# A change to a kernel

A Trainium2 kernel in Tile for eight cores. Each change is traced through the code before it is run; then its result is given, and at the end why.

## The inputs

From the reference program:

~~~python
kernel_name = 'mk_flamingo_gated_d1_seqx_r8_8a1ce5'
~~~

The reference program's inputs, by name, type and shape, before any split over the cores:

~~~text
x: bfloat16 [128, 64, 128]
ctx_1024: bfloat16 [128, 64, 128]
g_xattn: bfloat16 [1]
g_ffn: bfloat16 [1]
L0_xattn_Wq: bfloat16 [128, 128]
L0_xattn_Wk: bfloat16 [128, 128]
L0_xattn_Wv: bfloat16 [128, 128]
L0_xattn_Wp: bfloat16 [128, 128]
L0_xattn_bp: bfloat16 [128]
L0_ffn_gate_kernel: bfloat16 [128, 8]
L0_ffn_w0_kernel: bfloat16 [8, 128, 256]
L0_ffn_w1_kernel: bfloat16 [8, 128, 256]
L0_ffn_wo_kernel: bfloat16 [8, 256, 128]
~~~

## The kernel

This version passes the check below.

~~~python
import numpy as np
import ml_dtypes
from concourse import mybir
F32 = mybir.dt.float32
BF16 = mybir.dt.bfloat16
AF = mybir.ActivationFunctionType
OP = mybir.AluOpType
AX = mybir.AxisListType
NE = 8
def input_shard_spec():
    eight = ("core_a", "core_b", "hbm")
    return {"x": (eight, None, None), "ctx_1024": (eight, None, None)}
def _consts():
    pos = np.arange(64, dtype=np.float64)
    theta = 1.0 / 10000.0 ** (2.0 * np.arange(64) / 128.0)
    ang = pos[:, None] * theta[None, :]
    c = np.repeat(np.cos(ang), 2, axis=1)
    s = np.repeat(np.sin(ang), 2, axis=1)
    s[:, 0::2] *= -1.0
    feat = np.stack([c.T, s.T], axis=1).reshape(128, 128)
    tok = np.tile(np.stack([c, s], axis=1).reshape(64, 256), (2, 1))
    mask = np.zeros((128, 4, 64))
    for p in range(128):
        mask[p, (p % 32) // 8, :] = 1.0
    mask = np.ascontiguousarray(mask.reshape(128, 256).astype(ml_dtypes.bfloat16)).view(np.float32)
    f32 = np.concatenate([mask, feat, tok], axis=1).astype(np.float32)
    sel = np.zeros((128, 8, 128))
    for n in range(8):
        sel[n, n, :] = 1.0
    eye = np.eye(128)
    cen = (eye - 1.0 / 128.0).astype(ml_dtypes.bfloat16)
    return eye.astype(ml_dtypes.bfloat16), cen, sel.reshape(128, 1024).astype(ml_dtypes.bfloat16), f32
BIAS = (18500, 14700, 3000, 900)
ABIAS = (5900, 1500, 5100, 5800)
PBIAS = (27000, -900, 2700, 24600)
VBIAS = (10400, 2500, 3600, 2800)
WARM = 1.6
FILL = 0.0
RATE = 1.0
OWED = 200
CREDIT = 600
FILL_TO = 8000
KP = (0, 1, 2)
VP = (0, 1, 2, 3)
PB = {(0, 3), (0, 4), (0, 6), (0, 7), (1, 1), (1, 2), (1, 3), (2, 1), (2, 4), (2, 5), (2, 6), (3, 3)}
ENGINES = ("PE", "ACT", "DVE", "POOL", "SP")
LIMIT = {"s": 3, "a": 2, "b": 2, "o": 1, "gl": 4, "prod": 4, "xs": 3, "h1s": 3}
SAB = ("s", "a", "b")
class _Plan:
    def __init__(self):
        self.ops, self.writer, self.readers, self.kind, self.release = [], {}, {}, {}, {}
        self.bias, self.now_bias, self.warm, self.cols = [], 0, WARM, []
    def val(self, name, *kinds):
        self.kind[name] = kinds
    def at(self, name, t):
        self.release[name] = t
    def op(self, engines, fn, r=(), w=(), lat=0, heavy=0, cols=None):
        self.bias.append(self.now_bias)
        k = len(self.ops)
        engines = dict(engines)
        self.cols.append(cols if cols is not None else 1.2 * engines.get("PE", 0))
        if self.warm and "PE" in engines:
            engines["PE"] = int(engines["PE"] / self.warm)
        self.ops.append((engines, fn, tuple(r), tuple(w), lat, heavy))
        for n in r:
            self.readers.setdefault(n, []).append(k)
        for n in w:
            self.writer.setdefault(n, []).append(k)
    @staticmethod
    def gap(a, b):
        if a == b:
            return 0 if a == "PE" else 60
        return 205 if a == "PE" else 155
    def run(self, noise=None):
        n = len(self.ops)
        preds = [set() for _ in range(n)]
        for k, (_, _, r, w, _, _) in enumerate(self.ops):
            for name in r:
                preds[k].update(p for p in self.writer.get(name, ()) if p != k)
        succ = [[] for _ in range(n)]
        for k in range(n):
            for p in preds[k]:
                succ[p].append(k)
        cost = [max(o[5], min(o[0].values())) for o in self.ops]
        rank = [None] * n
        order, seen = [], [len(p) for p in preds]
        stack = [k for k in range(n) if not seen[k]]
        while stack:
            k = stack.pop()
            order.append(k)
            for j in succ[k]:
                seen[j] -= 1
                if not seen[j]:
                    stack.append(j)
        assert len(order) == n, [self.ops[k][2:4] for k in range(n) if seen[k]]
        for k in reversed(order):
            rank[k] = cost[k] + self.ops[k][4] + max([rank[j] + 150 for j in succ[k]], default=0)
        rank = [x + b for x, b in zip(rank, self.bias)]
        free = {e: 0 for e in ENGINES}
        used = {k: 0 for k in LIMIT}
        end, eng, done = [None] * n, [None] * n, []
        left = {name: len(v) for name, v in self.readers.items()}
        live, frees = set(), []
        wait = [len(p) for p in preds]
        ready = []
        def arrive(k):
            t = max([self.release.get(x, 0) for x in self.ops[k][2]], default=0)
            ready.append((k, t))
        for k in range(n):
            if not wait[k]:
                arrive(k)
        now, starts = 0, []
        while len(done) < n:
            for f in [f for f in frees if f[0] <= now]:
                used[f[1]] -= 1
                frees.remove(f)
            nxt, pick = None, None
            for k, rel in ready:
                engines, _, r, w, _, _ = self.ops[k]
                new, need, blocked = [], {}, False
                for x in w:
                    if x in self.kind and x not in live:
                        c = next((c for c in self.kind[x] if used[c] + need.get(c, 0) < LIMIT[c]), None)
                        blocked |= c is None
                        need[c] = need.get(c, 0) + 1
                        new.append((x, c))
                best = None
                for e, c in engines.items():
                    t = rel
                    for p in preds[k]:
                        t = max(t, end[p] + self.ops[p][4] + self.gap(eng[p], e))
                    fin = max(t, free[e], now) + c
                    if best is None or fin < best[0]:
                        best = (fin, e, c, max(t, free[e]))
                _, e, c, t = best
                if t <= now and not blocked:
                    key = (rank[k], -c)
                    if pick is None or key > pick[0]:
                        pick = (key, k, e, c, new)
                elif t > now and (nxt is None or t < nxt):
                    nxt = t
            if pick is None:
                later = [f[0] for f in frees]
                cand = [t for t in later + [nxt] if t is not None]
                assert cand, ("stuck", now, used, [x for x in live if left[x]], [self.ops[k][2:4] for k, _ in ready])
                now = min(cand)
                continue
            _, k, e, cost_, new = pick
            ready = [x for x in ready if x[0] != k]
            for x, c in new:
                live.add(x)
                used[c] += 1
                self.kind[x] = (c,)
            end[k], eng[k], free[e] = now + cost_, e, now + cost_
            starts.append((now, k, e))
            done.append(k)
            for x in self.ops[k][2]:
                left[x] -= 1
                if not left[x] and x in self.kind:
                    frees.append((end[k] + 150, self.kind[x][0]))
            for j in succ[k]:
                wait[j] -= 1
                if not wait[j]:
                    arrive(j)
        self.makespan = max(end)
        return starts
    def emit(self, starts, filler, until):
        last, owed = 0, 0.0
        for t, k, e in starts:
            if e == "PE" and t < until:
                owed += RATE * (t - last)
                n = max(0, int((t - last) / 66 + FILL) if t > 6000 else int((t - last - 60) / 130))
                n = max(n, int((owed - OWED) / 128)) if t > 6000 else n
                filler(n)
                owed -= 128 * n
            self.ops[k][1](e)
            if e == "PE":
                c = self.ops[k][0][e]
                owed = max(owed + RATE * c - self.cols[k], -CREDIT)
                last = t + c
def kernel(tc, ins, outs):
    nc = tc.nc
    out = outs[0]
    eye_np, cen_np, sel_np, f32_np = _consts()
    c_eye = nc.inline_tensor(eye_np, name="c_eye")
    c_cen = nc.inline_tensor(cen_np, name="c_cen")
    c_sel = nc.inline_tensor(sel_np, name="c_sel")
    c_f32 = nc.inline_tensor(f32_np, name="c_f32")
    NF = f32_np.shape[1]
    xv = ins["x"][:, :, :].flatten_outer_dims().rearrange("(h g p i) e -> h p g (i e)", h=2, g=2, i=2)
    cv = ins["ctx_1024"][:, :, :].flatten_outer_dims().rearrange("(h g p i) e -> h p g (i e)", h=2, g=2, i=2)
    with (
        tc.sbuf_pool(name="const", bufs=1) as cp,
        tc.sbuf_pool(name="act", bufs=1) as ap_,
        tc.sbuf_pool(name="work", bufs=4) as wk,
        tc.psum_pool(name="ps_s", bufs=3) as pss,
        tc.psum_pool(name="ps_a", bufs=2) as psa,
        tc.psum_pool(name="ps_b", bufs=2) as psb,
        tc.psum_pool(name="ps_o", bufs=1) as pso,
    ):
        x_in = [cp.tile([128, 4, 128], BF16, name=f"x_in{h}") for h in range(2)]
        ctx_in = [cp.tile([128, 4, 128], BF16, name=f"ctx_in{h}") for h in range(2)]
        ident = cp.tile([128, 128], BF16, name="ident")
        cen = cp.tile([128, 128], BF16, name="cen")
        sel8 = cp.tile([128, 8, 128], BF16, name="sel8")
        cf = cp.tile([128, NF], F32, name="cf")
        wload = [cp.tile([128, 128], BF16, name=f"wload{i}") for i in range(4)]
        gsc = cp.tile([128, 2], BF16, name="gsc")
        bpl = cp.tile([1, 128], BF16, name="bpl")
        gate = cp.tile([128, 8], BF16, name="gate")
        w0 = cp.tile([128, 8, 256], BF16, name="w0")
        w1 = cp.tile([128, 8, 256], BF16, name="w1")
        wo = cp.tile([128, 8, 2, 128], BF16, name="wo")
        gi = lambda t: t[:].rearrange("p (g i) e -> p g (i e)", i=2)
        nc.sync.dma_start(out=gi(x_in[0]), in_=xv[0])
        nc.scalar.dma_start(out=gi(ctx_in[0]), in_=cv[0])
        nc.sync.dma_start(out=ident[:], in_=c_eye[:, :])
        nc.scalar.dma_start(out=wload[1][:], in_=ins["L0_xattn_Wk"][:, :])
        nc.sync.dma_start(out=wload[0][:], in_=ins["L0_xattn_Wq"][:, :])
        nc.scalar.dma_start(out=cf[:, 0:256], in_=c_f32[:, 0:256])
        nc.sync.dma_start(out=wload[2][:], in_=ins["L0_xattn_Wv"][:, :])
        nc.scalar.preload_act_table_set("exp_and_others")
        nc.sync.dma_start(out=cf[:, 256:512], in_=c_f32[:, 256:512])
        nc.sync.dma_start(out=gi(ctx_in[1]), in_=cv[1])
        nc.sync.dma_start(out=gi(x_in[1]), in_=xv[1])
        nc.sync.dma_start(out=gsc[:, 0:1], in_=ins["g_xattn"][:].unsqueeze(0).to_broadcast([128, 1]))
        nc.sync.dma_start(out=gsc[:, 1:2], in_=ins["g_ffn"][:].unsqueeze(0).to_broadcast([128, 1]))
        nc.sync.dma_start(out=wload[3][:], in_=ins["L0_xattn_Wp"][:, :])
        nc.sync.dma_start(out=gate[:], in_=ins["L0_ffn_gate_kernel"][:, :])
        nc.sync.dma_start(out=cen[:], in_=c_cen[:, :])
        nc.sync.dma_start(out=bpl[:], in_=ins["L0_xattn_bp"][:].unsqueeze(0))
        nc.sync.dma_start(out=sel8[:].rearrange("p n m -> p (n m)"), in_=c_sel[:, :])
        nc.sync.dma_start(out=w0[:], in_=ins["L0_ffn_w0_kernel"][:, :, :].rearrange("n e h -> e n h"))
        nc.sync.dma_start(out=w1[:], in_=ins["L0_ffn_w1_kernel"][:, :, :].rearrange("n e h -> e n h"))
        nc.sync.dma_start(
            out=wo[:].rearrange("p n c e -> p n (c e)"),
            in_=ins["L0_ffn_wo_kernel"][:, :, :].rearrange("n (p c) e -> p n (c e)", c=2))
        msk = cf[:, 0:128].bitcast(BF16).rearrange("p (m q) -> p m q", m=4)
        ctab = cf[:, 128:256].rearrange("p (s q) -> p s q", s=2)
        vtab = cf[:, 256:512]
        ones1 = cp.tile([2, 128], BF16, name="ones1")
        mhalf = cp.tile([128, 4], F32, name="mhalf")
        vflat = [ap_.tile([128, 576], BF16, name=f"vblk{h}") for h in range(4)]
        vblk = [v[:].rearrange("p (a b c d) -> p a b c d", a=2, b=16, c=2) for v in vflat]
        th = cp.tile([128, 2], F32, name="th")
        thh = cp.tile([128, 1], F32, name="thh")
        Q4 = range(4)
        qt = lambda nm, shp, dt: [ap_.tile(shp, dt, name=f"{nm}{q}") for q in Q4]
        xT = qt("xT", [128, 256], BF16)
        xn = qt("xn", [128, 2, 128], BF16)
        xnT = qt("xnT", [128, 2, 128], BF16)
        qT = qt("qT", [128, 256], BF16)
        ctxT = qt("ctxT", [128, 256], BF16)
        kk = qt("kk", [128, 2, 256], BF16)
        vv = qt("vv", [128, 2, 2, 128], BF16)
        vvs = qt("vvs", [128, 2, 2, 128], BF16)
        kks = qt("kks", [128, 2, 256], BF16)
        qexp = qt("qexp", [128, 4, 4, 64], BF16)
        kT = qt("kT", [128, 256], BF16)
        pts = [[ap_.tile([128, 2, 2, 4, 64], BF16, name=f"pt{q}_{g}") for g in range(2)] for q in Q4]
        rec_all = ap_.tile([128, 4, 16, 2], F32, name="rec")
        rec = [rec_all[:, q] for q in Q4]
        okay = [ap_.tile([128, 128], BF16, name=f"okay{i}") for i in range(2)]
        onec = cp.tile([128, 1], BF16, name="onec")
        cnt = ap_.tile([1, 1], F32, name="cnt")
        bad = ap_.tile([1, 1], mybir.dt.int32, name="bad")
        attn = qt("attn", [128, 2, 128], BF16)
        aT = qt("aT", [128, 256], BF16)
        x1 = qt("x1", [128, 2, 128], F32)
        x2 = qt("x2", [128, 2, 128], BF16)
        x2T = qt("x2T", [128, 256], BF16)
        wTr = qt("wTr", [128, 256], BF16)
        wB = qt("wB", [128, 8, 256], BF16)
        res = qt("res", [128, 2, 128], BF16)
        every = qt("every", [128, 8, 256], BF16)
        st1, st2 = qt("st1", [128, 2, 6], F32), qt("st2", [128, 2, 6], F32)
        mv1, mv2 = qt("mv1", [128, 2, 2], F32), qt("mv2", [128, 2, 2], F32)
        ve1, ve2 = qt("ve1", [128, 2], F32), qt("ve2", [128, 2], F32)
        rs1, rs2 = qt("rs1", [128, 2], F32), qt("rs2", [128, 2], F32)
        top, ss = qt("top", [128, 2, 8], F32), qt("ss", [128, 2, 1], F32)
        uu, sel, tt = qt("uu", [128, 2, 8], F32), qt("sel", [128, 2, 8], F32), qt("tt", [128, 2, 8], F32)
        ww = qt("ww", [128, 2, 128], BF16)
        wd = [nc.dram_tensor(f"wd{q}", [8, 256], BF16) for q in Q4]
        wall = [cp.tile([128, 128], BF16, name=f"wall{i}") for i in range(3)]
        wallv = cp.tile([128, 256], BF16, name="wallv")
        gcc = cp.tile([128, 2, 8], BF16, name="gcc")
        gc_f = cp.tile([128, 8], F32, name="gc_f")
        wpg_f = cp.tile([128, 8], F32, name="wpg_f")
        wpr = cp.tile([128, 136], BF16, name="wpr")
        wpg_lo = cp.tile([128, 8], BF16, name="wpg_lo")
        idg = cp.tile([128, 136], BF16, name="idg")
        bpr = cp.tile([2, 136], BF16, name="bpr")
        bps = cp.tile([1, 128], BF16, name="bps")
        bpc = cp.tile([128, 2], BF16, name="bpc")
        bg = cp.tile([2, 8], F32, name="bg")
        plan = _Plan()
        EN_ = {"DVE": nc.vector, "POOL": nc.gpsimd}
        op, val, at = plan.op, plan.val, plan.at
        T = {}
        pools = {"s": pss, "a": psa, "b": psb, "o": pso}
        def bank(name, shape, dt):
            if name not in T:
                (k,) = plan.kind[name]
                T[name] = pools[k].tile(shape, dt, name=k)
            return T[name]
        def work(name, shape, dt):
            if name not in T:
                T[name] = wk.tile(shape, dt, name=plan.kind[name][0])
            return T[name]
        def copy(e, out, in_):
            if e == "ACT":
                return nc.scalar.copy(out, in_)
            return nc.vector.tensor_copy(out=out, in_=in_)
        def vset(q):
            nc.vector.memset(vflat[q][:].bitcast(F32), 0.0)
            for b in range(2):
                nc.vector.memset(vblk[q][64 * b : 64 * b + 64, :, :, b, 8:9], 1.0)
        sw = lambda a: a.rearrange("p (m t) -> p m t", t=2)
        xt = lambda src, q: [src[q // 2][:, 2 * (q % 2) + i, :] for i in range(2)]
        def transp(name, srcs):
            p = bank(name, [128, 2, 128], BF16)
            for i, s in enumerate(srcs):
                nc.tensor.transpose(p[0 : s.free_size(), i, :], s, ident[:])
        def wtr(i):
            nc.tensor.transpose(bank(f"ptw{i}", [128, 2, 128], BF16)[:, 0, :], wload[i][:], ident[:])
        for nm, t in (("inx01", 11020), ("ident", 11700), ("ctx01", 11600), ("Wk", 12050), ("Wq", 12300), ("cfa", 12800),
                      ("Wv", 13000), ("cfb", 13600), ("ctx23", 14000), ("inx23", 14400), ("g", 14800), ("Wp", 15300),
                      ("gate", 15600), ("cen", 16100), ("bpl", 16300), ("sel8", 16700), ("w0", 18600), ("w1", 20200), ("wo", 21800)):
            at(nm, t - 8700)
        xs_ = {0: "inx01", 1: "inx01", 2: "inx23", 3: "inx23"}
        cs_ = {0: "ctx01", 1: "ctx01", 2: "ctx23", 3: "ctx23"}
        for q in Q4:
            op({"DVE": 350}, lambda e, q=q: vset(q), w=[f"vset{q}"])
        def ev(name, n):
            return {"ACT": int(51 + 0.833 * n), "DVE": int(66 + 0.52 * n)}
        val("ptw0", "s", "a", "b"), val("ptw1", "s", "a", "b"), val("ptw2", "s", "a", "b"), val("ptw3", "s", "a", "b")
        op({"PE": 107}, lambda e: wtr(1), r=["Wk", "ident"], w=["ptw1"])
        def f(e):
            p = T["ptw1"][:, 0, :]
            copy(e, wall[1][:], p)
            for t in range(2):
                copy(e, sw(wall[2][:])[:, :, t], sw(p)[:, :, 1 - t])
        op({"ACT": 370, "DVE": 393}, f, r=["ptw1"], w=["wallk"])
        op({"PE": 107}, lambda e: wtr(0), r=["Wq", "ident"], w=["ptw0"])
        op(ev("", 128), lambda e: copy(e, wall[0][:], T["ptw0"][:, 0, :]), r=["ptw0"], w=["wallq"])
        op({"PE": 107}, lambda e: wtr(2), r=["Wv", "ident"], w=["ptw2"])
        def f(e):
            p = T["ptw2"][:, 0, :]
            copy(e, wallv[:, 0:128], p)
            for t in range(2):
                copy(e, sw(wallv[:, 128:256])[:, :, t], sw(p)[:, :, 1 - t])
        op({"ACT": 370, "DVE": 393}, f, r=["ptw2"], w=["wallv"])
        def f(e):
            nc.scalar.activation(th[:], gsc[:], AF.Tanh)
            nc.scalar.mul(thh[:], th[:, 1:2], 0.5)
        op({"ACT": 300}, f, r=["g"], w=["th"])
        op({"PE": 107}, lambda e: wtr(3), r=["Wp", "ident"], w=["ptw3"])
        def f(e):
            if e == "ACT":
                nc.scalar.mul(wpr[:, 0:128], T["ptw3"][:, 0, :], th[:, 0:1])
            else:
                nc.vector.tensor_scalar(out=wpr[:, 0:128], in0=T["ptw3"][:, 0, :], scalar1=th[:, 0:1], scalar2=None, op0=OP.mult)
        op({"ACT": 251, "DVE": 200}, f, r=["ptw3", "th"], w=["wpr"])
        val("pg", "s"), val("pg2", "s"), val("pb1", "s"), val("pb2", "s")
        op({"PE": 30}, lambda e: nc.tensor.matmul(bank("pg", [128, 8], F32)[:], lhsT=cen[:], rhs=gate[:], start=True, stop=True),
           r=["cen", "gate"], w=["pg"])
        def f(e):
            nc.vector.tensor_copy(out=gc_f[:], in_=T["pg"][:])
            nc.vector.tensor_copy(out=gcc[:, 0, :], in_=gc_f[:])
            nc.vector.tensor_tensor(out=gcc[:, 1, :], in0=gc_f[:], in1=gcc[:, 0, :], op=OP.subtract)
        op({"DVE": 480}, f, r=["pg"], w=["gcc"])
        def f(e):
            p = bank("pg2", [128, 8], F32)
            for r in range(2):
                nc.tensor.matmul(p[:], lhsT=wload[3][:], rhs=gcc[:, r, :], start=(r == 0), stop=(r == 1))
        op({"PE": 60}, f, r=["gcc", "Wp"], w=["pg2"])
        def f(e):
            nc.vector.tensor_scalar(out=wpg_f[:], in0=T["pg2"][:], scalar1=th[:, 0:1], scalar2=None, op0=OP.mult)
            nc.vector.tensor_copy(out=wpr[:, 128:136], in_=wpg_f[:])
            nc.vector.tensor_tensor(out=wpg_lo[:], in0=wpg_f[:], in1=wpr[:, 128:136], op=OP.subtract)
        op({"DVE": 540}, f, r=["pg2", "th"], w=["wpg"])
        def f(e):
            nc.gpsimd.tensor_copy(out=idg[:, 0:128], in_=ident[:])
            nc.gpsimd.tensor_copy(out=idg[:, 128:136], in_=gcc[:, 0, :])
        op({"POOL": 400}, f, r=["gcc", "ident"], w=["idg"])
        op({"DVE": 163}, lambda e: nc.vector.tensor_scalar(out=bps[:], in0=bpl[:], scalar1=th[0:1, 0:1], scalar2=None, op0=OP.mult),
           r=["bpl", "th"], w=["bps"])
        op({"PE": 90}, lambda e: nc.tensor.transpose(bank("pb1", [128, 128], BF16)[:, 0:1], bps[:], ident[0:1, 0:1]),
           r=["bps", "ident"], w=["pb1"])
        def f(e):
            nc.vector.memset(bpc[:], 0.0)
            nc.vector.memset(bpr[:], 0.0)
            nc.vector.memset(ones1[:], 1.0)
            nc.vector.tensor_copy(out=bpr[0:1, 0:128], in_=bps[:])
            nc.vector.tensor_copy(out=bpc[:, 0:1], in_=T["pb1"][:, 0:1])
        op({"DVE": 480}, f, r=["pb1", "bps"], w=["bpc"])
        def f(e):
            p = bank("pb2", [2, 8], F32)
            for r in range(2):
                nc.tensor.matmul(p[:], lhsT=bpc[:], rhs=gcc[:, r, :], start=(r == 0), stop=(r == 1))
        op({"PE": 30}, f, r=["bpc", "gcc"], w=["pb2"])
        def f(e):
            nc.vector.tensor_copy(out=bg[:], in_=T["pb2"][:])
            nc.vector.tensor_copy(out=bpr[0:1, 128:136], in_=bg[0:1, :])
        op({"DVE": 210}, f, r=["pb2"], w=["bpr"])
        def front(q):
            def f(e):
                if q == 0:
                    nc.vector.memset(mhalf[:], -0.5)
                x = xt(x_in, q)
                for j in range(2):
                    nc.vector.bn_stats(out=st1[q][:, j, :], in_=x[j])
                for j in range(2):
                    nc.vector.bn_aggr(out=mv1[q][:, j, :], in_=st1[q][:, j, :])
                nc.vector.tensor_scalar(out=ve1[q][:], in0=mv1[q][:, :, 1], scalar1=1e-5, scalar2=None, op0=OP.add)
            op({"DVE": 720}, f, r=[xs_[q]], w=[f"mv1{q}"])
            op({"POOL": 664}, lambda e: nc.gpsimd.tensor_tensor(out=rs1[q][:], in0=ve1[q][:], in1=mhalf[:, 0:2], op=OP.pow),
               r=[f"mv1{q}"], w=[f"rs1{q}"])
            def f(e):
                x = xt(x_in, q)
                for j in range(2):
                    EN_[e].tensor_scalar(
                        out=xn[q][:, j, :], in0=x[j], scalar1=mv1[q][:, j, 0:1], scalar2=rs1[q][:, j : j + 1],
                        op0=OP.subtract, op1=OP.mult)
            op({"DVE": 446, "POOL": 1540}, f, r=[f"rs1{q}"], w=[f"xn{q}"])
            val(f"pxn{q}", *SAB)
            op({"PE": 214}, lambda e: transp(f"pxn{q}", [xn[q][:, j, :] for j in range(2)]), r=[f"xn{q}", "ident"], w=[f"pxn{q}"])
            op(ev("", 256), lambda e: copy(e, xnT[q][:], T[f"pxn{q}"][:]), r=[f"pxn{q}"], w=[f"xnT{q}"])
            val(f"pq{q}", *SAB)
            op({"PE": 213}, lambda e: nc.tensor.matmul(
                bank(f"pq{q}", [128, 256], F32)[:], lhsT=wall[0][:], rhs=xnT[q][:].rearrange("e i p -> e p i"), start=True, stop=True),
               r=[f"xnT{q}", "wallq"], w=[f"pq{q}"])
            op({"ACT": 264, "DVE": 335}, lambda e: copy(e, qT[q][:], T[f"pq{q}"][:]), r=[f"pq{q}"], w=[f"qT{q}"])
            op({"DVE": 600}, lambda e: nc.vector.tensor_tensor(
                out=qexp[q][:], in0=qT[q][:].rearrange("p (b q) -> p b q", q=64).unsqueeze(2).to_broadcast([128, 4, 4, 64]),
                in1=msk.unsqueeze(1).to_broadcast([128, 4, 4, 64]), op=OP.mult), r=[f"qT{q}", "cfa"], w=[f"qexp{q}"])
            val(f"pc{q}", *SAB)
            op({"PE": 214}, lambda e: transp(f"pc{q}", xt(ctx_in, q)), r=[cs_[q], "ident"], w=[f"pc{q}"])
            nat = lambda dst, p: (dst[:].rearrange("e (p i) -> e i p", i=2), p[:])
            op(ev("", 256), lambda e: copy(e, *nat(ctxT[q], T[f"pc{q}"])), r=[f"pc{q}"], w=[f"ctxT{q}"])
            val(f"pk{q}", *SAB)
            def f(e):
                p = bank(f"pk{q}", [128, 2, 256], F32)
                for r in range(2):
                    nc.tensor.matmul(p[:, r, :], lhsT=wall[1 + r][:], rhs=ctxT[q][:], start=True, stop=True)
            op({"PE": 426}, f, r=[f"ctxT{q}", "wallk"], w=[f"pk{q}"])
            kv = lambda a: a[:].rearrange("p s (b q) -> p s b q", q=64)
            if q in KP:
                op({"ACT": 478}, lambda e: nc.scalar.copy(kks[q][:], T[f"pk{q}"][:]), r=[f"pk{q}"], w=[f"kks{q}"])
                op({"POOL": 1107}, lambda e: nc.gpsimd.tensor_tensor(
                    out=kv(kk[q]), in0=kv(kks[q]), in1=ctab.unsqueeze(2).to_broadcast([128, 2, 4, 64]), op=OP.mult),
                   r=[f"kks{q}", "cfa"], w=[f"kk{q}"])
            else:
                op({"DVE": 602}, lambda e: nc.vector.tensor_tensor(
                    out=kv(kk[q]), in0=kv(T[f"pk{q}"]), in1=ctab.unsqueeze(2).to_broadcast([128, 2, 4, 64]), op=OP.mult),
                   r=[f"pk{q}", "cfa"], w=[f"kk{q}"])
            op({"DVE": 202, "POOL": 623}, lambda e: (nc.vector if e == "DVE" else nc.gpsimd).tensor_tensor(
                out=kT[q][:], in0=kk[q][:, 0, :], in1=kk[q][:, 1, :], op=OP.add), r=[f"kk{q}"], w=[f"kT{q}"])
            val(f"pv{q}", *SAB)
            plan.now_bias = VBIAS[q]
            def f(e):
                p = bank(f"pv{q}", [128, 2, 256], F32)
                for t in range(2):
                    nc.tensor.matmul(p[:, t, :], lhsT=ctxT[q][:, 128 * t : 128 * t + 128], rhs=wallv[:], start=True, stop=True)
            op({"PE": 426}, f, r=[f"ctxT{q}", "wallv"], w=[f"pv{q}"])
            va = lambda a: a[:].rearrange("p t s f -> p t (s f)")
            if q in VP:
                op({"ACT": 478}, lambda e: nc.scalar.copy(va(vvs[q]), T[f"pv{q}"][:]), r=[f"pv{q}"], w=[f"vvs{q}"])
                op({"POOL": 1107}, lambda e: nc.gpsimd.tensor_tensor(
                    out=va(vv[q]), in0=va(vvs[q]), in1=vtab.unsqueeze(1).to_broadcast([128, 2, 256]), op=OP.mult),
                   r=[f"vvs{q}", "cfb"], w=[f"vv{q}"])
            else:
                op({"DVE": 602}, lambda e: nc.vector.tensor_tensor(
                    out=va(vv[q]), in0=T[f"pv{q}"][:], in1=vtab.unsqueeze(1).to_broadcast([128, 2, 256]), op=OP.mult),
                   r=[f"pv{q}", "cfb"], w=[f"vv{q}"])
            for b in range(2):
                ps = slice(64 * b, 64 * b + 64)
                op({"DVE": 202, "POOL": 623}, lambda e, b=b, ps=ps: (nc.vector if e == "DVE" else nc.gpsimd).tensor_tensor(
                    out=vblk[q][ps, :, :, b, 0:8],
                    in0=vv[q][ps, :, 0, :].rearrange("p t (h d) -> p t h d", d=8),
                    in1=vv[q][ps, :, 1, :].rearrange("p t (h d) -> p t h d", d=8), op=OP.add),
                   r=[f"vv{q}", f"vset{q}"], w=[f"vblk{q}"])
            val(f"pxt{q}", "s")
            op({"PE": 214}, lambda e: transp(f"pxt{q}", xt(x_in, q)), r=[xs_[q], "ident", f"pt{q}0"], w=[f"pxt{q}"])
            op(ev("", 256), lambda e: copy(e, *nat(xT[q], T[f"pxt{q}"])), r=[f"pxt{q}"], w=[f"xT{q}"])
        def attention(q):
            for gp in range(2):
                val(f"sa{q}{gp}", "a"), val(f"sb{q}{gp}", "b")
                def f(e, gp=gp):
                    sc = [bank(f"s{'ab'[g]}{q}{gp}", [128, 2, 4, 64], F32) for g in range(2)]
                    for s in range(2):
                        for b in range(2):
                            for g in range(2):
                                gg, bt = 2 * gp + g, 2 * s + b
                                nc.tensor.matmul(
                                    sc[g][64 * b : 64 * b + 64, s, :, :],
                                    lhsT=kT[q][32 * gg : 32 * gg + 32, 64 * bt : 64 * bt + 64],
                                    rhs=qexp[q][32 * gg : 32 * gg + 32, bt, :, :],
                                    start=True, stop=True, skip_group_check=True)
                op({"PE": 430}, f, cols=512, r=[f"kT{q}", f"qexp{q}"], w=[f"sa{q}{gp}", f"sb{q}{gp}", "scm"])
                for g in range(2):
                    op({"ACT": 478}, lambda e, g=g, gp=gp: nc.scalar.activation(
                        pts[q][gp][:, g], T[f"s{'ab'[g]}{q}{gp}"][:], AF.Exp, scale=float(1.0 / np.sqrt(8.0))),
                       r=[f"s{'ab'[g]}{q}{gp}"], w=[f"pt{q}{gp}"])
            val(f"ov{q}", "s")
            for hh in range(2):
                def f(e, hh=hh):
                    ovt = bank(f"ov{q}", [128, 512], F32)
                    ov = ovt[:, 0:288].rearrange("p (h b d) -> p h b d", h=16, b=2)
                    for hd in range(8 * hh, 8 * hh + 8):
                        for s in range(2):
                            nc.tensor.matmul(
                                ov[64 * s : 64 * s + 64, hd, :, :],
                                lhsT=pts[q][hd // 8][:, (hd // 4) % 2, s, hd % 4, :],
                                rhs=vblk[q][:, s, hd, :, :], start=True, stop=True, skip_group_check=True)
                op({"PE": 850}, f, cols=288, r=[f"pt{q}{hh}", f"vblk{q}"] + ([f"ovx{q}"] if hh else []), w=[f"ov{q}"] + ([] if hh else [f"ovx{q}"]))
            def f(e):
                ov = T[f"ov{q}"][:, 0:288].rearrange("p (h b d) -> p h b d", h=16, b=2)
                nc.vector.reciprocal(out=rec[q], in_=ov[:, :, :, 8])
                nc.vector.tensor_tensor(
                    out=attn[q][:].rearrange("p b (h d) -> p h b d", d=8), in0=ov[:, :, :, 0:8],
                    in1=rec[q].unsqueeze(3).to_broadcast([128, 16, 2, 8]), op=OP.mult)
            op({"DVE": 730}, f, r=[f"ov{q}"], w=[f"attn{q}", f"rec{q}"])
        def guard():
            flat = rec_all[:].rearrange("p q h b -> p (q h b)")
            def f(e):
                nc.vector.tensor_scalar(out=okay[0][:], in0=flat, scalar1=1e-30, scalar2=None, op0=OP.is_ge)
                nc.vector.scalar_tensor_tensor(out=okay[1][:], in0=flat, scalar=1e30, in1=okay[0][:], op0=OP.is_le, op1=OP.mult)
            op({"DVE": 400}, f, r=[f"rec{q}" for q in Q4], w=["okay"])
            val("pok", "s")
            op({"PE": 107}, lambda e: nc.tensor.matmul(
                bank("pok", [1, 128], F32)[:], lhsT=onec[:], rhs=okay[1][:], start=True, stop=True), r=["okay"], w=["pok"])
            def f(e):
                nc.vector.reduce_sum(out=cnt[:], in_=T["pok"][:], axis=AX.X)
                nc.vector.tensor_scalar(out=bad[:], in0=cnt[:], scalar1=16383.5, scalar2=None, op0=OP.is_lt)
            op({"DVE": 300}, f, r=["pok"], w=["bad"])
        def true_max_attention(q):
            for gg in range(4):
                for s in range(2):
                    sc = psa.tile([128, 4, 64], F32, name="a")
                    for b in range(2):
                        for hd in range(4):
                            bt = 2 * s + b
                            nc.tensor.matmul(
                                sc[64 * b : 64 * b + 64, hd, :], lhsT=qexp[q][32 * gg : 32 * gg + 32, bt, hd, :],
                                rhs=kT[q][32 * gg : 32 * gg + 32, 64 * bt : 64 * bt + 64],
                                start=True, stop=True, skip_group_check=True)
                    top_ = wk.tile([128, 4], F32, name="rowmax")
                    low = wk.tile([128, 4, 64], F32, name="shifted")
                    pr = wk.tile([128, 4, 64], BF16, name="probs")
                    nc.vector.reduce_max(out=top_[:], in_=sc[:], axis=AX.X)
                    nc.vector.tensor_tensor(out=low[:], in0=sc[:], in1=top_[:].unsqueeze(2).to_broadcast([128, 4, 64]), op=OP.subtract)
                    nc.scalar.activation(pr[:], low[:], AF.Exp, scale=float(1.0 / np.sqrt(8.0)))
                    pb = psb.tile([128, 4, 64], BF16, name="b")
                    for b in range(2):
                        rows = slice(64 * b, 64 * b + 64)
                        for hd in range(4):
                            nc.tensor.transpose(pb[rows, hd, :], pr[rows, hd, :], ident[rows, rows])
                    nc.vector.tensor_copy(out=pts[q][gg // 2][:, gg % 2, s], in_=pb[:])
        def post(q):
            val(f"pat{q}", "s")
            op({"PE": 214}, lambda e: transp(f"pat{q}", [attn[q][:, b, :] for b in range(2)]), r=[f"attn{q}"], w=[f"pat{q}", f"patm{q}"])
            op(ev("", 256), lambda e: copy(
                e, aT[q][:].rearrange("f (s b q) -> f b s q", s=2, b=2),
                T[f"pat{q}"][:].rearrange("f b (s q) -> f b s q", s=2)), r=[f"pat{q}"], w=[f"aT{q}"])
            val(f"pp{q}", "s")
            def f(e):
                pp = bank(f"pp{q}", [128, 2, 136], F32)
                mm = nc.tensor.matmul
                for i in range(2):
                    o, ol, lx = pp[:, i, :], pp[:, i, 128:136], xT[q][:, i::2]
                    mm(o, lhsT=lx, rhs=idg[:], start=(i == 0), stop=False, skip_group_check=True)
                    mm(ol, lhsT=lx, rhs=gcc[:, 1, :], start=False, stop=False, skip_group_check=True)
                    mm(o, lhsT=ones1[:], rhs=bpr[:], start=False, stop=False, skip_group_check=True)
            op({"PE": 500}, f, cols=288, r=[f"xT{q}", "idg", "gcc", "bpr", "bpc", "wpr", "wpg", f"patm{q}"], w=[f"pp{q}", f"ppx{q}"])
            def f(e):
                pp = T[f"pp{q}"]
                mm = nc.tensor.matmul
                for i in range(2):
                    o, ol, la = pp[:, i, :], pp[:, i, 128:136], aT[q][:, i::2]
                    mm(o, lhsT=la, rhs=wpr[:], start=False, stop=False, skip_group_check=True)
                    mm(ol, lhsT=la, rhs=wpg_lo[:], start=False, stop=(i == 1), skip_group_check=True)
            op({"PE": 260}, f, r=[f"ppx{q}", f"aT{q}", "wpr", "wpg"], w=[f"pp{q}"])
            def f(e):
                xo = T[f"pp{q}"][:, :, 0:128]
                for i in range(2):
                    nc.vector.bn_stats(out=st2[q][:, i, :], in_=xo[:, i, :])
                for i in range(2):
                    nc.vector.bn_aggr(out=mv2[q][:, i, :], in_=st2[q][:, i, :])
                nc.vector.tensor_scalar(out=ve2[q][:], in0=mv2[q][:, :, 1], scalar1=1e-5, scalar2=None, op0=OP.add)
            op({"DVE": 740}, f, r=[f"pp{q}"], w=[f"mv2{q}"])
            op({"POOL": 664}, lambda e: nc.gpsimd.tensor_tensor(out=rs2[q][:], in0=ve2[q][:], in1=mhalf[:, 0:2], op=OP.pow),
               r=[f"mv2{q}"], w=[f"rs2{q}"])
            op({"ACT": 264, "DVE": 335}, lambda e: copy(e, x1[q][:], T[f"pp{q}"][:, :, 0:128]), r=[f"pp{q}"], w=[f"x1{q}"])
            def f(e):
                lg = T[f"pp{q}"][:, :, 128:136]
                bc = lambda a: a.to_broadcast([128, 2, 8])
                for i in range(2):
                    nc.vector.max(out=top[q][:, i, :], in_=lg[:, i, :])
                nc.vector.tensor_tensor(out=sel[q][:], in0=lg, in1=bc(top[q][:, :, 1:2]), op=OP.is_ge)
                nc.vector.tensor_tensor(out=ss[q][:], in0=top[q][:, :, 0:1], in1=top[q][:, :, 1:2], op=OP.add)
                nc.vector.scalar_tensor_tensor(out=uu[q][:], in0=bc(ss[q][:]), scalar=-0.5, in1=lg, op0=OP.mult, op1=OP.add)
            op({"DVE": 530}, f, r=[f"pp{q}"], w=[f"uu{q}"])
            def f(e):
                for i in range(2):
                    EN_[e].tensor_scalar(
                        out=x2[q][:, i, :], in0=x1[q][:, i, :], scalar1=mv2[q][:, i, 0:1], scalar2=rs2[q][:, i : i + 1],
                        op0=OP.subtract, op1=OP.mult)
            op({"DVE": 512, "POOL": 1540}, f, r=[f"x1{q}", f"rs2{q}"], w=[f"x2{q}"])
            def f(e):
                for i in range(2):
                    nc.scalar.activation(tt[q][:, i, :], uu[q][:, i, :], AF.Tanh, scale=rs2[q][:, i : i + 1])
            op({"ACT": 386}, f, r=[f"uu{q}", f"rs2{q}"], w=[f"tt{q}"])
            op({"DVE": 85}, lambda e: nc.vector.scalar_tensor_tensor(
                out=ww[q][:, :, 0:8], in0=tt[q][:], scalar=1.0, in1=sel[q][:], op0=OP.add, op1=OP.mult), r=[f"tt{q}"], w=[f"ww{q}"])
            val(f"px2{q}", "s")
            op({"PE": 214}, lambda e: transp(f"px2{q}", [x2[q][:, i, :] for i in range(2)]), r=[f"x2{q}"], w=[f"px2{q}"])
            op(ev("", 256), lambda e: copy(e, x2T[q][:], T[f"px2{q}"][:].rearrange("e i p -> e (i p)")), r=[f"px2{q}"], w=[f"x2T{q}"])
            val(f"pw{q}", "s")
            op({"PE": 214}, lambda e: transp(f"pw{q}", [ww[q][:, i, 0 : 8 if q else 128] for i in range(2)]), r=[f"ww{q}"], w=[f"pw{q}"])
            def f(e):
                np_ = 8 if q else 128
                src = T[f"pw{q}"][0:np_].rearrange("e i p -> e (i p)")
                if e == "ACT":
                    nc.scalar.mul(wTr[q][0:np_, :], src, thh[0:np_, :])
                else:
                    nc.vector.tensor_scalar(out=wTr[q][0:np_, :], in0=src, scalar1=thh[0:np_, :], scalar2=None, op0=OP.mult)
            op({"ACT": 358, "DVE": 260}, f, r=[f"pw{q}", "th"], w=[f"wTr{q}"])
            if q > 0:
                op({"SP": 600}, lambda e: nc.sync.dma_start(out=wd[q][:, :], in_=wTr[q][0:8, :]), r=[f"wTr{q}"], w=[f"wd{q}"], lat=1700)
                op({"SP": 600}, lambda e: nc.sync.dma_start(
                    out=wB[q][:].rearrange("p n t -> p (n t)"),
                    in_=wd[q][:, :].rearrange("n t -> (n t)").unsqueeze(0).to_broadcast([128, 2048])),
                   r=[f"wd{q}"], w=[f"wB{q}{n}" for n in range(0, 8, 2)], lat=3300)
        def moe(q):
            val(f"acc{q}", "o")
            for n in range(NE):
                i = f"{q}{n}"
                if n % 2 == 0:
                    val(f"xs{i}", "xs")
                    def f(e, n=n, i=i):
                        xs = work(f"xs{i}", [128, 2, 256], BF16)
                        xb = x2T[q][:].unsqueeze(1).to_broadcast([128, 2, 256])
                        src = T[f"wb{i}"][:] if e == "DVE" else wB[q][:, n : n + 2, :]
                        (nc.vector if e == "DVE" else nc.gpsimd).tensor_tensor(out=xs[:], in0=src, in1=xb, op=OP.mult)
                    if q == 0:
                        val(f"wb{i}", "s")
                        def g(e, n=n, i=i):
                            pb = bank(f"wb{i}", [128, 2, 256], F32)
                            for r in range(2):
                                nc.tensor.matmul(pb[:, r, :], lhsT=sel8[:, n + r, :], rhs=wTr[q][:], start=True, stop=True)
                        op({"PE": 426}, g, r=[f"wTr{q}", "sel8"], w=[f"wb{i}"])
                        if n < 4:
                            op({"DVE": 602}, f, r=[f"wb{i}", f"x2T{q}"], w=[f"xs{i}"])
                        else:
                            op({"ACT": 478}, lambda e, n=n, i=i: nc.scalar.copy(wB[q][:, n : n + 2, :], T[f"wb{i}"][:]),
                               r=[f"wb{i}"], w=[f"wB{i}"])
                    if q > 0 or n >= 4:
                        op({"POOL": 1107}, f, r=[f"wB{i}", f"x2T{q}"], w=[f"xs{i}"])
                val(f"h0{i}", "a"), val(f"h1{i}", "b"), val(f"gl{i}", "gl"), val(f"prod{i}", "prod")
                xsn = f"xs{q}{n - n % 2}"
                def f(e, n=n, i=i):
                    a = bank(f"h0{i}", [128, 2, 256], F32)
                    for c in range(2):
                        nc.tensor.matmul(a[:, c, :], lhsT=w0[:, n, c::2], rhs=x2T[q][:], start=True, stop=True)
                op({"PE": 270}, f, r=[f"x2T{q}", "w0", "scm"], w=[f"h0{i}"])
                op({"ACT": 478}, lambda e, i=i: nc.scalar.activation(work(f"gl{i}", [128, 2, 256], BF16)[:], T[f"h0{i}"][:], AF.Silu),
                   r=[f"h0{i}", "silu"], w=[f"gl{i}"])
                def f(e, n=n, i=i, xsn=xsn):
                    b = bank(f"h1{i}", [128, 2, 256], F32)
                    for c in range(2):
                        nc.tensor.matmul(b[:, c, :], lhsT=w1[:, n, c::2], rhs=T[xsn][:, n % 2, :], start=True, stop=True)
                op({"PE": 270}, f, r=[xsn, "w1", "scm"], w=[f"h1{i}"])
                if (q, n) in PB:
                    val(f"h1s{i}", "h1s")
                    op({"ACT": 478}, lambda e, i=i: nc.scalar.copy(work(f"h1s{i}", [128, 2, 256], BF16)[:], T[f"h1{i}"][:]),
                       r=[f"h1{i}"], w=[f"h1s{i}"])
                    op({"POOL": 1107, "DVE": 331}, lambda e, i=i: EN_[e].tensor_tensor(
                        out=work(f"prod{i}", [128, 2, 256], BF16)[:], in0=T[f"h1s{i}"][:], in1=T[f"gl{i}"][:], op=OP.mult),
                       r=[f"h1s{i}", f"gl{i}"], w=[f"prod{i}"])
                else:
                    op({"DVE": 602}, lambda e, i=i: nc.vector.tensor_tensor(
                        out=work(f"prod{i}", [128, 2, 256], BF16)[:], in0=T[f"h1{i}"][:], in1=T[f"gl{i}"][:], op=OP.mult),
                       r=[f"h1{i}", f"gl{i}"], w=[f"prod{i}"])
                def f(e, n=n, i=i):
                    acc = bank(f"acc{q}", [128, 2, 128], F32)
                    prod = T[f"prod{i}"]
                    for c in range(2):
                        for k in range(2):
                            nc.tensor.matmul(
                                acc[:, k, :], lhsT=prod[:, c, 128 * k : 128 * k + 128], rhs=wo[:, n, c, :],
                                start=(n == 0 and c == 0 and k == 0), stop=(n == 7 and c == 1 and k == 1),
                                skip_group_check=True)
                op({"PE": 265}, f, r=[f"prod{i}", "wo"] + ([f"o{q}{n - 1}"] if n else [f"o{q - 1}7"] if q else []), heavy=650, w=[f"acc{q}", f"o{i}"])
            op({"DVE": 335}, lambda e: nc.vector.tensor_tensor(out=res[q][:], in0=T[f"acc{q}"][:], in1=x1[q][:], op=OP.add),
               r=[f"acc{q}", f"x1{q}"], w=[f"res{q}"], lat=2000)
        first, last, pv = [], [], []
        for q in Q4:
            plan.now_bias = BIAS[q]
            front(q)
            plan.now_bias = ABIAS[q]
            attention(q)
            pv.append(len(plan.ops))
        plan.now_bias = 0
        guard()
        op({"ACT": 1283}, lambda e: None, r=[f"pt{q}{g}" for q in Q4 for g in range(2)], w=["silu"])
        for q in Q4:
            plan.now_bias = PBIAS[q]
            first.append(len(plan.ops))
            post(q)
            plan.now_bias, plan.warm = 0, 0
            moe(q)
            last.append(len(plan.ops))
            plan.warm = WARM
        starts = plan.run()
        dum = cp.tile([128, 128], BF16, name="dum")
        idle = pso.tile([128, 128], F32, name="o")
        def filler(n):
            for _ in range(n):
                nc.tensor.matmul(idle[:], lhsT=dum[:], rhs=dum[:], start=True, stop=True, skip_group_check=True)
        EN = mybir.EngineType
        with tc.manual_schedule(engines={EN.PE, EN.Activation, EN.DVE, EN.Pool}):
            nc.vector.memset(dum[:], 1.0)
            nc.gpsimd.memset(onec[:], 1.0)
            nc.vector.memset(ww[0][:].rearrange("p a b -> p (a b)").bitcast(F32), 0.0)
            plan.emit(starts, filler, next(t for t, k, e in starts if "silu" in plan.ops[k][3]) + FILL_TO)
        flag = nc.values_load(bad[0:1, 0:1], min_val=0, max_val=1)
        with tc.If(flag > 0):
            T.clear()
            for q in Q4:
                true_max_attention(q)
                for k in [*range(pv[q] - 3, pv[q]), *range(first[q], last[q])]:
                    plan.ops[k][1](next(iter(plan.ops[k][0])))
        ov_ = out[:, :, :].flatten_outer_dims().rearrange("(r q p i) e -> q p r (i e)", r=8, q=4, i=2)
        with tc.collective(replica_groups=[list(range(8))], shared_outs=[e[:] for e in every], sems=4) as cc:
            incs = []
            for q in range(4):
                incs.append(cc.remote_dma_broadcast_einops(
                    every[q][:], res[q][:].rearrange("p j e -> p (j e)"),
                    remote_sem=cc.sems[q], repeat="R p f -> S p R f"))
            for q in range(4):
                cc.wait_inc(cc.sems[q], incs[q], acquire=[every[q][:]])
        for q in range(4):
            for k, eng in enumerate((nc.sync, nc.scalar)):
                eng.dma_start(out=ov_[q][:, 4 * k : 4 * k + 4, :], in_=every[q][:, 4 * k : 4 * k + 4, :])
~~~

## The check

Each version is built for the chip and then run in the instruction-level simulator with its race detector on. The run must end, and the outputs must be finite and agree with the reference within bounds. A version can fail by a data race, a semaphore race, a deadlock, NaN or inf, wrong values, a read of memory that it has not written, or a refusal by the build. The simulator fills memory that was never written with NaN and refuses most reads of bytes that still belong to an earlier tile. Tile gives a tile its slot at its first write; tiles of one tag take their slots in the order in which the code first writes them, while other ready work may be reordered; a deadlock over slots is found when the kernel is built.

## Change 1, to the kernel above

~~~diff
--- before.py
+++ after.py
@@ -261,6 +261,10 @@
         rec_all = ap_.tile([128, 4, 16, 2], F32, name="rec")
         rec = [rec_all[:, q] for q in Q4]
         okay = [ap_.tile([128, 128], BF16, name=f"okay{i}") for i in range(2)]
+        pay = [ap_.tile([128, 256 + 2 * (q == 0)], BF16, name=f"pay{q}") for q in Q4]
+        res = [t[:, 0:256].rearrange("p (i e) -> p i e", i=2) for t in pay]
+        every = [ap_.tile([128, 8, 256 + 2 * (q == 0)], BF16, name=f"every{q}") for q in Q4]
+        again = qt("again", [128, 8, 256], BF16)
         onec = cp.tile([128, 1], BF16, name="onec")
         cnt = ap_.tile([1, 1], F32, name="cnt")
         bad = ap_.tile([1, 1], mybir.dt.int32, name="bad")
@@ -271,8 +275,6 @@
         x2T = qt("x2T", [128, 256], BF16)
         wTr = qt("wTr", [128, 256], BF16)
         wB = qt("wB", [128, 8, 256], BF16)
-        res = qt("res", [128, 2, 128], BF16)
-        every = qt("every", [128, 8, 256], BF16)
         st1, st2 = qt("st1", [128, 2, 6], F32), qt("st2", [128, 2, 6], F32)
         mv1, mv2 = qt("mv1", [128, 2, 2], F32), qt("mv2", [128, 2, 2], F32)
         ve1, ve2 = qt("ve1", [128, 2], F32), qt("ve2", [128, 2], F32)
@@ -525,15 +527,9 @@
             flat = rec_all[:].rearrange("p q h b -> p (q h b)")
             def f(e):
                 nc.vector.tensor_scalar(out=okay[0][:], in0=flat, scalar1=1e-30, scalar2=None, op0=OP.is_ge)
-                nc.vector.scalar_tensor_tensor(out=okay[1][:], in0=flat, scalar=1e30, in1=okay[0][:], op0=OP.is_le, op1=OP.mult)
-            op({"DVE": 400}, f, r=[f"rec{q}" for q in Q4], w=["okay"])
-            val("pok", "s")
-            op({"PE": 107}, lambda e: nc.tensor.matmul(
-                bank("pok", [1, 128], F32)[:], lhsT=onec[:], rhs=okay[1][:], start=True, stop=True), r=["okay"], w=["pok"])
-            def f(e):
-                nc.vector.reduce_sum(out=cnt[:], in_=T["pok"][:], axis=AX.X)
-                nc.vector.tensor_scalar(out=bad[:], in0=cnt[:], scalar1=16383.5, scalar2=None, op0=OP.is_lt)
-            op({"DVE": 300}, f, r=["pok"], w=["bad"])
+                nc.vector.scalar_tensor_tensor(out=okay[1][:], in0=flat, scalar=1e30, in1=okay[0][:], op0=OP.is_le, op1=OP.mult,
+                    accum_out=pay[0][:, 256:257])
+            op({"DVE": 470}, f, r=[f"rec{q}" for q in Q4], w=["okay"])
         def true_max_attention(q):
             for gg in range(4):
                 for s in range(2):
@@ -692,8 +688,8 @@
                                 start=(n == 0 and c == 0 and k == 0), stop=(n == 7 and c == 1 and k == 1),
                                 skip_group_check=True)
                 op({"PE": 265}, f, r=[f"prod{i}", "wo"] + ([f"o{q}{n - 1}"] if n else [f"o{q - 1}7"] if q else []), heavy=650, w=[f"acc{q}", f"o{i}"])
-            op({"DVE": 335}, lambda e: nc.vector.tensor_tensor(out=res[q][:], in0=T[f"acc{q}"][:], in1=x1[q][:], op=OP.add),
-               r=[f"acc{q}", f"x1{q}"], w=[f"res{q}"], lat=2000)
+            op({"DVE": 335}, lambda e: nc.vector.tensor_tensor(out=res[q], in0=T[f"acc{q}"][:], in1=x1[q][:], op=OP.add),
+               r=[f"acc{q}", f"x1{q}"] + ["okay"] * (q == 0), w=[f"res{q}"], lat=2000)
         first, last, pv = [], [], []
         for q in Q4:
             plan.now_bias = BIAS[q]
@@ -724,6 +720,20 @@
             nc.gpsimd.memset(onec[:], 1.0)
             nc.vector.memset(ww[0][:].rearrange("p a b -> p (a b)").bitcast(F32), 0.0)
             plan.emit(starts, filler, next(t for t, k, e in starts if "silu" in plan.ops[k][3]) + FILL_TO)
+        ov_ = out[:, :, :].flatten_outer_dims().rearrange("(r q p i) e -> q p r (i e)", r=8, q=4, i=2)
+        def gather(dst, src, *also):
+            with tc.collective(replica_groups=[list(range(8))], shared_outs=[t[:] for t in dst], sems=4) as cc:
+                incs = [cc.remote_dma_broadcast_einops(dst[q][:], src[q], remote_sem=cc.sems[q], repeat="R p f -> S p R f") for q in range(4)]
+                for q in range(4):
+                    cc.wait_inc(cc.sems[q], incs[q], acquire=[dst[q][:]])
+            for q in range(4):
+                for k, eng in enumerate((nc.sync, nc.scalar)):
+                    eng.dma_start(out=ov_[q][:, 4 * k : 4 * k + 4, :], in_=dst[q][:, 4 * k : 4 * k + 4, 0:256])
+        gather(every, [t[:] for t in pay])
+        total = pss.tile([1, 8], F32, name="s")
+        nc.tensor.matmul(total[:], lhsT=onec[:], rhs=every[0][:, :, 256], start=True, stop=True)
+        nc.vector.reduce_sum(out=cnt[:], in_=total[:], axis=AX.X)
+        nc.vector.tensor_scalar(out=bad[:], in0=cnt[:], scalar1=131071.5, scalar2=None, op0=OP.is_gt)
         flag = nc.values_load(bad[0:1, 0:1], min_val=0, max_val=1)
         with tc.If(flag > 0):
             T.clear()
@@ -731,15 +741,4 @@
                 true_max_attention(q)
                 for k in [*range(pv[q] - 3, pv[q]), *range(first[q], last[q])]:
                     plan.ops[k][1](next(iter(plan.ops[k][0])))
-        ov_ = out[:, :, :].flatten_outer_dims().rearrange("(r q p i) e -> q p r (i e)", r=8, q=4, i=2)
-        with tc.collective(replica_groups=[list(range(8))], shared_outs=[e[:] for e in every], sems=4) as cc:
-            incs = []
-            for q in range(4):
-                incs.append(cc.remote_dma_broadcast_einops(
-                    every[q][:], res[q][:].rearrange("p j e -> p (j e)"),
-                    remote_sem=cc.sems[q], repeat="R p f -> S p R f"))
-            for q in range(4):
-                cc.wait_inc(cc.sems[q], incs[q], acquire=[every[q][:]])
-        for q in range(4):
-            for k, eng in enumerate((nc.sync, nc.scalar)):
-                eng.dma_start(out=ov_[q][:, 4 * k : 4 * k + 4, :], in_=every[q][:, 4 * k : 4 * k + 4, :])
+            gather(again, [t[:, 0:256] for t in pay])
~~~

### Trace

1. Hunks, in order.
 - Hunk 1: adds `pay[0]` [128,258] and `pay[1..3]` [128,256], BF16. `res` becomes views of `pay` columns 0:256. `every[0]` is [128,8,258], and `again` is four tiles [128,8,256].
 - Hunk 2: drops the old `res` and `every`.
 - Hunk 3: the guard loses the `pok` matmul and the count. `scalar_tensor_tensor` gains `accum_out=pay[0][:, 256:257]`.
 - Hunk 4: the final add writes `res[q]`, and for q=0 also lists "okay" as read.
 - Hunk 5: the first gather moves before the flag. `total` [1,8] uses PSUM tag "s". `bad` is computed with `is_gt` against 131071.5.
 - Hunk 6: the old collective goes, and `gather(again, ...)` enters the `If`.

2. Space. Per quarter, the large "act" tiles are: five of 512, kk/vv/vvs/kks 4096, qexp 2048, kT 512, pts 4096, attn/aT 1024, x1 1024, x2/x2T/wTr 1536, wB 4096, pay 512, every 4096, again 4096, ww 512. That is 30,208 bytes, about 121,000 for four. Constants and vblk are about 30 KB, work tags about 23 KB. The total near 177 KB is far from the roughly 208 KB usable that the Trainium skill gives under "SBUF size". Space closes.

3. Shapes of `res`. `t[:, 0:256].rearrange("p (i e) -> p i e", i=2)` is [128,2,128], matching `acc` and `x1`. `res[q]` is now already an AP, and the only printed user drops the `[:]`. The gather uses `pay` directly. Names close.

4. The accumulator. For each partition `okay[1]` holds 128 ones when every reciprocal is in range, so the sum is 128, exact in BF16. Could the builder refuse a BF16 accumulator output? The deciding check is not printed, and the Trainium skill does not say; this remains a risk. Does the accumulation add, given `op1=OP.mult`? The call's definition is also not printed; a sum is the evident use.

5. The count. `rhs=every[0][:, :, 256]` is [128,8], `onec` is [128,1], and the output is [1,8] F32, one bank. Each column gives 128*128 = 16384. Eight cores give 131072, exact in F32. The test is `is_gt` 131071.5, so `bad`=1 exactly when all reciprocals are good. The old test was `cnt < 16383.5`, giving 0 on good data. The sense is reversed: on ordinary inputs the fallback now executes on all cores. All cores see the same eight numbers, so all take the same branch and the inner collective has all its peers.

6. Does forcing the fallback spoil values? Take q=0, gg=0, s=0: `sc` rows 64b..64b+63 receive query rows against 64 keys. The row maximum is subtracted, Exp applied, the [64,64] blocks transposed, and `pts[0][0][:, 0, 0]` receives key-major probabilities, the layout the `ov` matmul reads. Softmax is invariant to the shift. The middle trip gg=2 writes `pts[q][1][:, 0, s]`, and the last, gg=3, writes `pts[q][1][:, 1, s]`. The three operations before `pv[q]` are the two `ov` halves and the normalisation. Values stay right.

7. Operands left for the fallback. `xT`, `idg`, `gcc`, `bpr`, `wpr`, `thh` and `ww[0]` columns 8:128 (memset) keep their content. `T.clear()` forces new PSUM and work tiles. Wrong values are not found on this path.

8. Two writers of `pay[q]`. The first gather reads `pay[q]`, then the fallback rewrites `res[q]`. `wait_inc(cc.sems[q], ...)` shows arrival from peers, not that local sends have finished reading. The send's own completion wait is generated by Tile from the tile access; that line is not printed. Remote writes go to `again`, not `every`, so a fast peer cannot overwrite bytes whose output DMA is still reading. `out` is written twice, and the order depends on the same dependency tracking. No certain race follows.

9. Coverage of `pay[0]`. Who writes columns 256 and 257?
 - `res[0]` covers 0:256.
 - `accum_out=pay[0][:, 256:257]` covers column 256 only, one BF16 element of two bytes.
 - The manual block's memsets cover `dum`, `onec` and `ww[0]`, none of them `pay`.
 Column 257, bytes 514 and 515 of every partition, has no writer.

10. Who reads column 257? `gather(every, [t[:] for t in pay])` passes the whole of `pay[0]`, 258 columns, as the broadcast source for q=0. Had the accumulator been a four-byte value over 256:258, the pad would be filled; it is two bytes. The DMA therefore reads never-written bytes on all 128 partitions of every core.

11. Does the unwritten value reach anything computed? The output DMA takes `0:256` and the matmul takes column 256, so column 257 of `every[0]` is copied and then unused. The output stays finite. The failure is the read itself, which the check lists as a fault. It is unconditional: it lies in the first gather, ahead of the flag and of the fallback.

12. The removed guard operations held `pok` on tag "s". `total` takes a slot of that tag after all plan tiles; earlier tiles have had their last reads, so no slot cycle appears. Adding "okay" to the reads of the q=0 final add is only an ordering edge: "okay" waits on the `rec` values of all four quarters, none of which waits on `res0`. Acyclic.

13. Weighing. The reversed comparison changes which path runs, but that path computes the same result. The BF16 accumulator and the rewritten send source are possible faults whose deciding lines are unseen. The one fault present on every schedule is the 258-column send with column 257 unwritten. The forecast is a read of never-written memory at the first gather. The remaining doubt is whether a DMA copy of unused bytes is refused, since nothing consumes them.

Verdict before the run: it reads memory that it has not written, or goes out of bounds (chance of passing: 36 in 100).

### Result

The version read memory that it had not written, or went out of bounds.

~~~text
concourse.bass_interp.WorkerFailure: Worker process crashed during simulation: 2 (exit code 1)
Worker 2 raised RuntimeError: Attempt to read data for sbuf tensor pay0_217 (id: 86) accessed memory that's partially uninitialized
~~~

## Trying a fix

Steps 9 and 10 found it: worker 2's `pay0_217` is `pay[0]`, partially uninitialized because column 257 has no writer before the send. The repair must write that column once, keeping the pad. Step 5's reversed `is_gt` also needs mending, so only bad counts trigger recomputation.

~~~diff
--- before.py
+++ after.py
@@ -719,4 +719,5 @@
             nc.vector.memset(dum[:], 1.0)
             nc.gpsimd.memset(onec[:], 1.0)
+            nc.vector.memset(pay[0][:, 257:258], 0.0)
             nc.vector.memset(ww[0][:].rearrange("p a b -> p (a b)").bitcast(F32), 0.0)
             plan.emit(starts, filler, next(t for t, k, e in starts if "silu" in plan.ops[k][3]) + FILL_TO)
@@ -734,5 +735,5 @@
         nc.tensor.matmul(total[:], lhsT=onec[:], rhs=every[0][:, :, 256], start=True, stop=True)
         nc.vector.reduce_sum(out=cnt[:], in_=total[:], axis=AX.X)
-        nc.vector.tensor_scalar(out=bad[:], in0=cnt[:], scalar1=131071.5, scalar2=None, op0=OP.is_gt)
+        nc.vector.tensor_scalar(out=bad[:], in0=cnt[:], scalar1=131071.5, scalar2=None, op0=OP.is_lt)
         flag = nc.values_load(bad[0:1, 0:1], min_val=0, max_val=1)
         with tc.If(flag > 0):
~~~

The result covers 0:256, the accumulator 256 and the memset 257, so all 258 columns are written before the first gather. No space is added. A good total of 131072 now gives `bad` = 0 and skips the fallback. The remaining risks are the accumulator's meaning, which would force the fallback if it were not a sum, and a race between the two gathers. The build passed already, so a pass is likely. Chance of passing: 80 in 100.

The patched version passed the check.

The run confirms that 258 written columns pass the check; the patched version was not run on a chip. The memset cures the unwritten read and adds one small write. The `is_lt` hunk was not tested alone. "A good total of 131072 now gives `bad` = 0" holds if the accumulator sums, a guess the forecast admits; no result names the branch taken. Dropping the pad column would also remove the unwritten read, but no such version was run.

## Why change 1 failed

The rule is the check's: a version can fail by a read of memory that it has not written, even where nothing uses the bytes. Before the change `res[q]` had exactly the 256 columns that the final add wrote, and the send read no others. For results on a chip (not run), the stray byte pair is harmless: the output DMA takes `0:256` and the matmul takes column 256.

The trace in hindsight. Steps 9 and 10 decided it. One sentence of step 9 is too narrow: `plan.emit` runs inside the manual block too, so its memsets also cover `vflat`, `mhalf`, `bpc`, `bpr` and `ones1`. None of these is `pay`, so the conclusion of the step stands.

The first result settles step 13's doubt: this send of unwritten bytes is refused even though nothing uses them. The BF16 accumulator doubt of step 4 is closed as to the build, since the program reached simulation. That the accumulator adds under `op1=OP.mult` is still a guess.

The reversed test of step 5 was a fault of sense, apart from the reported one: good counts would take the fallback and bad ones would skip it. The patched version turns it back. If the accumulator sums, ordinary data now skips the fallback, so its pass does not test the values argued in step 6 or the rewrite of `pay` in step 8. Step 8 rested on a left-out line, and the run does not settle it.

To carry over. When a send buffer is widened to carry an extra value, list the writers of each added column by dtype size, and compare that range with the whole slice the send reads, padding included.
